# A change to a kernel

A Trainium2 kernel in Tile. Each change is traced through the code before it is run; then its result is given, and at the end why.

## The inputs

The reference program's inputs, by name, type and shape:

~~~text
x: float32 [128, 128, 256]
adj: float32 [128, 128, 128]
L0_gnn_w_se: float32 [3, 256]
L0_gnn_b_se: float32 [3]
L0_gnn_conv1_w: float32 [256, 256, 1]
L0_gnn_bn1_g: float32 [256]
L0_gnn_bn1_b: float32 [256]
L0_gnn_bn1_m: float32 [256]
L0_gnn_bn1_v: float32 [256]
L0_gnn_conv2_w: float32 [256, 256, 17]
L0_gnn_bn2_g: float32 [256]
L0_gnn_bn2_b: float32 [256]
L0_gnn_bn2_m: float32 [256]
L0_gnn_bn2_v: float32 [256]
L0_gnn_w_msg: float32 [256, 256]
L0_gnn_b_msg: float32 [256]
L0_gnn_w_ih: float32 [768, 512]
L0_gnn_b_ih: float32 [768]
L0_gnn_w_hh: float32 [768, 256]
L0_gnn_b_hh: float32 [768]
L1_gnn_W1: float32 [5, 256, 512]
L1_gnn_b1: float32 [5, 512]
L1_gnn_W2: float32 [5, 512, 256]
L1_gnn_b2: float32 [5, 256]
L1_gnn_fusion_w: float32 [5]
~~~

## The kernel

This version passes the check below. Parts that the changes do not touch are left out, as marked.

~~~python
from contextlib import ExitStack
import numpy as np
import concourse.bass as bass
import concourse.tile as tile
from concourse import mybir
from concourse._compat import with_exitstack
FP = mybir.dt.float32
AF = mybir.ActivationFunctionType
ALU = mybir.AluOpType
PSUM = bass.MemoryType.PSUM
DRAM = bass.MemoryType.DRAM
B, N, D = 128, 128, 256
TAPS, PAD = 17, 8
HID = 512
EPS = 1e-5
P = 128
GB = 4
NQ = B // GB
F = 80
OB = F - TAPS + 1
NB = N // OB
BG = P // NB
BQ = BG // GB
NBAT = B // BG
NF = F // 2 - 1
SB = 16
QS = SB // GB
NBLK = B // SB
GROUPS = [list(range(25)), list(range(9)), [0, 9, 10, 11, 12, 13, 14],
          [6, 7, 8, 12, 13, 14], [3, 4, 5, 9, 10, 11]]
NG = len(GROUPS)
SIZES = [len(g) for g in GROUPS]
OFFS = [sum(SIZES[:i]) for i in range(NG)]
NR = sum(SIZES)
NN = 25
RP = 64
WIDE = 32
def _runs():
    out = []
    for g, nodes in enumerate(GROUPS):
        i = 0
        while i < len(nodes):
            j = i
            while j + 1 < len(nodes) and nodes[j + 1] == nodes[j] + 1:
                j += 1
            out.append((OFFS[g] + i, nodes[i], j - i + 1))
            i = j + 1
    return out
# ... lines 49 to 74 left out
def _constants():
    row_node = [n for g in GROUPS for n in g]
    row_group = [i for i, g in enumerate(GROUPS) for _ in g]
    fwd, inv, tap = _fourier()
    parts = {
# ... lines 80 to 97 left out
    for j in range(GB):
        for role, factors in roles.items():
            for ch in range(3):
                k = WIDE * j + 3 * role + ch
                parts["sel"][ch, k] = 1
                parts["emb"][k] = np.array(factors).T.reshape(-1)
    for r, (n, g) in enumerate(zip(row_node, row_group)):
        for s in range(2):
            k = s * RP + r
# ... lines 107 to 115 left out
    at, o = {}, 0
    for name, a in parts.items():
        at[name] = (o, o + a.shape[1])
        o += a.shape[1]
    return np.concatenate(list(parts.values()), 1).astype(np.float32), at
CONSTS, CAT = _constants()
CFIRST = CAT["tap"][1]
VECS = [("bn1_g", 2), ("bn1_b", 2), ("bn1_m", 2), ("bn1_v", 2), ("bn2_g", 2), ("bn2_b", 2),
# ... lines 124 to 128 left out
NVEC = _o
class Lane:
    def __init__(self, programs, ahead=1, weight=1.0):
        self.waiting, self.ahead, self.weight = list(programs), ahead, weight
        self.running = []
        self.done = 0.0
    def fill(self, now):
        while self.waiting and len(self.running) < self.ahead:
            self.running.append([self.waiting.pop(0), now])
        return bool(self.running)
    def first(self):
        return min(self.running, key=lambda r: r[1])
class Order:
    def __init__(self):
        self.now = 0.0
    def run(self, *lanes, until=None):
        for lane in lanes:
            lane.done = 0.0
        while True:
            live = [lane for lane in lanes if lane.fill(self.now)]
            if not live or (until is not None and until not in live):
                return
            live.sort(key=lambda lane: lane.done / lane.weight)
            picks = [(lane, lane.first()) for lane in live]
            lane, r = next((p for p in picks if p[1][1] <= self.now),
                           min(picks, key=lambda p: p[1][1]))
            self.now = max(self.now, r[1])
            step = next(r[0], None)
            if step is None:
                lane.running.remove(r)
                continue
            self.now += step[0]
            lane.done += step[0]
            r[1] = self.now + step[1]
@with_exitstack
def kernel_body(ctx: ExitStack, tc: tile.TileContext, x, adj, consts, vecs, w_se, conv1_w,
                    conv2_w, w_msg, b_msg, w_ih, w_hh, W1, W2, b2, fusion_w, out):
    nc = tc.nc
    ctx.enter_context(tc.manual_schedule())
    dr = ctx.enter_context(tc.tile_pool(name="dr", bufs=1, space=DRAM))
    cp = ctx.enter_context(tc.tile_pool(name="cp", bufs=1))
    wp = ctx.enter_context(tc.tile_pool(name="wp", bufs=1))
    f2 = ctx.enter_context(tc.tile_pool(name="f2", bufs=2))
    pgat = ctx.enter_context(tc.tile_pool(name="pgat", bufs=3, space=PSUM))
    ptmp = ctx.enter_context(tc.tile_pool(name="ptmp", bufs=5, space=PSUM))
    hTd = [dr.tile([P, 2, 512], FP, name=f"hTd{q}") for q in range(NQ)]
    wfd = dr.tile([F, D, D], FP, name="wfd")
    xmd = [dr.tile([P, 2, 512], FP, name=f"xmd{q}") for q in range(NQ)]
    yd = [dr.tile([P, F, D], FP, name=f"yd{b}") for b in range(NBAT)]
    x1d = [dr.tile([SB, WIDE, D], FP, name=f"x1d{b}") for b in range(NBLK)]
    cst = cp.tile([P, CONSTS.shape[1]], FP, name="cst")
    nc.scalar.dma_start(out=cst[:, :CFIRST], in_=consts[:, :CFIRST])
    vec = cp.tile([P, NVEC], FP, name="vec")
    nc.scalar.dma_start(out=vec, in_=vecs)
    def c(name):
        a, b = CAT[name]
        return cst[:, a:b]
    def v(name, i=None):
        a, b = VAT[name]
        return vec[:, a:b] if i is None else vec[:, a + i:a + i + 1]
    ident = c("ident")
    fwd, inv = c("fwd"), c("inv")
    def weight(pool, src, shape, pattern, name, eng, **kw):
        t = pool.tile(shape, FP, name=name)
        eng.dma_start(out=t, in_=src.rearrange(pattern, p=P, **kw))
        return t
    wmsg = wp.tile([P, 2, D], FP, name="wmsg")
    bmsg = cp.tile([P, D], FP, name="bmsg")
    def load_late():
        nc.sync.dma_start(out=wse, in_=w_se.rearrange("(k p) o -> p k o", p=P))
        nc.sync.dma_start(out=cst[:, CFIRST:], in_=consts[:, CFIRST:])
        nc.sync.dma_start(out=wmsg, in_=w_msg.rearrange("(k p) o -> p k o", p=P))
        nc.sync.dma_start(out=bmsg, in_=b_msg.partition_broadcast(P))
    scl, sft = {}, {}
    brz = cp.tile([P, 4], FP, name="brz")
    wse9 = wp.tile([P, 2, WIDE], FP, name="wse9")
    embb = cp.tile([P, 4], FP, name="embb")
    emb = c("emb")
    def moments(src, tag):
        st = f2.tile([P, 4, 6], FP, tag=tag + "st", name="st")
        mv = f2.tile([P, 4, 2], FP, tag=tag + "mv", name="mv")
        rs = f2.tile([P, 4], FP, tag=tag + "rs", name="rs")
        for t in range(4):
            nc.vector.bn_stats(st[:, t], src[:, t])
            nc.vector.bn_aggr(mv[:, t], st[:, t])
        nc.vector.tensor_scalar(rs, mv[:, :, 1], EPS, None, op0=ALU.add)
        nc.gpsimd.tensor_tensor(rs, rs, c("mhalf")[:, :4], ALU.pow)
        return mv, rs
    def normalize(dst, src, mv, rs):
        for t in range(4):
            nc.vector.tensor_scalar(dst[:, t], src[:, t], mv[:, t, 0:1], rs[:, t:t + 1],
                                    op0=ALU.subtract, op1=ALU.mult)
    def fold():
        s = cp.tile([P, 4], FP, name="s_bn")
        t = cp.tile([P, 4], FP, name="t_bn")
        for i, bn in enumerate(("bn1", "bn2")):
            scl[bn], sft[bn] = s[:, 2 * i:2 * i + 2], t[:, 2 * i:2 * i + 2]
            nc.vector.tensor_scalar(scl[bn], v(bn + "_v"), EPS, None, op0=ALU.add)
        nc.gpsimd.tensor_tensor(s, s, c("mhalf")[:, :4], ALU.pow)
        MOM[0] = moments(XA[0], "a")
# ... lines 229 to 232 left out
        prow = ptmp.tile([P, 4, P], FP, tag="tmp", name="prow")
        wide = tw.tile([P, 4, P], FP, tag="wide", name="wide", bufs=1)
        for i, a in enumerate((scl["bn1"][:, 0:1], scl["bn1"][:, 1:2], sft["bn1"][:, 0:1],
                               sft["bn1"][:, 1:2])):
            nc.vector.tensor_copy(wide[:, i], a.to_broadcast([P, P]))
# ... lines 238 to 243 left out
    def fold_gates():
        wrz, wn, whn = LATE["wrz"], LATE["wn"], LATE["whn"]
        x_in = w_ih.rearrange("(a k p) o -> k p a o", a=2, k=2)
        for slot, (i, k) in ((0, (0, 0)), (1, (0, 1)), (3, (1, 1)), (4, (1, 0))):
            nc.sync.dma_start(out=wrz[:, slot, 0],
                              in_=w_hh[k * P:(k + 1) * P, i * D:(i + 1) * D])
            nc.sync.dma_start(out=wrz[:, slot, 1:], in_=x_in[k, :, :, i * D:(i + 1) * D])
            nc.sync.dma_start(out=wn[:, slot],
                              in_=x_in[k, :, :, 2 * D + i * P:2 * D + (i + 1) * P])
            yield 0.0, 8.0
        nc.sync.dma_start(out=whn, in_=w_hh[:, 2 * D:].rearrange("(k p) o -> p k o", p=P))
        for w in (wrz, wn):
            for dst, a, b, op in ((6, 0, 4, ALU.subtract), (4, 4, 3, ALU.add),
                                  (5, 4, 0, ALU.subtract), (2, 1, 5, ALU.subtract)):
                nc.gpsimd.tensor_tensor(w[:, dst], w[:, a], w[:, b], op)
                yield 0.0, 5.0
            nc.gpsimd.tensor_scalar(w[:, 3], w[:, 3], -1.0, None, op0=ALU.mult)
            yield 0.0, 5.0
    def fold_embedding():
        nc.vector.memset(wse9, 0.0)
        for role in range(3):
            nc.vector.tensor_copy(wse9[:, :, 3 * role:3 * role + 3], wse[:, :, :3])
        pbs = ptmp.tile([P, 512], FP, tag="tmp", name="pbs")
        nc.tensor.matmul(pbs[:, :1], c("sel"), v("b_se"), start=True, stop=True)
        bse = cp.tile([P, 1], FP, name="bse")
        nc.vector.tensor_copy(bse, pbs[:, :1])
        nc.vector.scalar_tensor_tensor(embb, emb[:, 4:8], bse, emb[:, 8:12],
                                       op0=ALU.mult, op1=ALU.add)
        yield 1.5, 0.0
    lab, turn = ExitStack(), []
    xf = lab.enter_context(tc.tile_pool(name="xf", bufs=1, side="right"))
    X = xf.tile([P, 2, F, P], FP, name="X")
    c1w = xf.tile([P, 2, D], FP, name="c1w")
    brow = xf.tile([P, D], FP, name="brow")
    LATE, XA, MOM = {}, {}, {}
    A_DONE, B_DONE, G_DONE, C_DONE = set(), set(), {-1}, set()
    def take_turn(name, bufs, **kw):
        while turn:
            turn.pop().close()
        turn.append(ExitStack())
        LATE[name] = turn[-1].enter_context(
            tc.tile_pool(name=name, bufs=bufs, side="right", **kw))
    def load_x(t, q):
        for j in range(GB):
            nc.sync.dma_start(out=t[j * WIDE:(j + 1) * WIDE],
                              in_=x[q * GB + j].rearrange("(t n) c -> n t c", n=WIDE))
    def load_xa(q):
        if q not in XA:
            XA[q] = LATE["ab"].tile([P, 4, D], FP, tag="xa", name=f"xa{q}", bufs=4)
            load_x(XA[q], q)
    def stage_a(q):
        ab = LATE["ab"]
        for n in range(q, min(q + 3, (q // BQ + 1) * BQ)):
            if n not in XA:
                load_xa(n)
                if n == q:
                    yield 0.0, 6.0
        if q not in MOM:
            MOM[q] = moments(XA[q], "a")
            yield 0.0, 3.0
            normalize(XA[q], XA[q], *MOM[q])
            yield 0.0, 2.0
        xn = XA[q]
        hT = ab.tile([P, 2, 512], FP, tag="hTa", name=f"hTa{q}")
        for cc in range(2):
            ph = ptmp.tile([P, 4, GB, WIDE], FP, tag="tmp", name=f"ph{q}_{cc}")
            for t in range(4):
                nc.tensor.transpose(ph[:, t].rearrange("p j n -> p (j n)"),
                                    xn[:, t, cc * P:(cc + 1) * P], ident)
            nc.scalar.activation(
                hT[:, cc].rearrange("p (j t n) -> p t j n", j=GB, t=4), ph, AF.Relu)
        yield 0.9, 2.4
        nc.gpsimd.dma_start(out=hTd[q], in_=hT)
        h1 = ab.tile([P, GB, D], FP, tag="h1", name=f"h1{q}")
        for h in range(2):
            pc = ptmp.tile([P, 2, D], FP, tag="tmp", name=f"pc{q}_{h}")
            for i in range(2):
                for k in range(2):
                    nc.tensor.matmul(pc[:, i], hT[:, k, (2 * h + i) * N:(2 * h + i + 1) * N],
                                     c1w[:, k], start=(k == 0), stop=(k == 1))
            s = slice(2 * h, 2 * h + 2)
            nc.vector.tensor_tensor(h1[:, s], pc, brow[:, None, :].to_broadcast([P, 2, D]),
                                    ALU.add)
            nc.scalar.activation(h1[:, s], h1[:, s], AF.Relu)
            yield 1.75, 2.0 * h
        for h in range(2):
            for k in range(2):
                pf = ptmp.tile([P, 2, D], FP, tag="tmp", name=f"pf{q}_{k}_{h}")
                for i in range(2):
                    nc.tensor.matmul(pf[:, i, :F * NB], h1[:, 2 * h + i, k * P:(k + 1) * P],
                                     fwd, start=True, stop=True)
                g0 = (q % BQ * GB + 2 * h) * NB
                dst = X[:, k, :, g0:g0 + 2 * NB].rearrange("p f (g b) -> p f g b", b=NB)
                src = pf[:, :, :F * NB].rearrange("p g (f b) -> p f g b", b=NB)
                if (k, h) == (0, 0):
                    nc.vector.tensor_copy(dst, src)
                else:
                    nc.scalar.activation(dst, src, AF.Copy)
            yield 1.1, 0.0
        A_DONE.add(q)
    mid = ExitStack()
    tw = mid.enter_context(tc.tile_pool(name="tw", bufs=2))
    wse = tw.tile([P, 2, 67], FP, tag="wse", name="wse", bufs=1)
    wts = []
    def load_taps(n, *engines):
        wt = tw.tile([P, 16, D], FP, tag="wt", name=f"wt{n}")
        src = conv2_w.rearrange("(r n i) t o -> n t r i o", r=4, n=4)[n]
        for r in range(4):
            engines[r % len(engines)].dma_start(out=wt[32 * r:32 * r + 16], in_=src[:16, r])
        engines[0].dma_start(out=wt[16::32], in_=src[16])
        wts.append(wt)
    def tap_weights():
        yield 0.0, 0.0
        for n in range(4):
            if n:
                if n < 3:
                    load_taps(n + 1, nc.sync, nc.gpsimd)
                if n == 1:
                    load_late()
            for m in range(8):
                if m % 2 == 0:
                    ws = tw.tile([P, 4, 4, D], FP, tag="ws", name=f"ws{n}_{m}")
                pws = [(pgat if r < 3 else ptmp).tile([P, 2, D], FP, tag="gat" if r < 3 else "tmp",
                                                      name=f"pw{n}_{m}_{r}") for r in range(4)]
                for r in range(4):
                    rows = slice(32 * r, 32 * r + TAPS)
                    nc.tensor.matmul(pws[r][:F], c("tap")[rows], wts[n][rows, 2 * m:2 * m + 2],
                                     start=True, stop=True)
                i = m % 2 * 2
                for r in range(4):
                    if r < 2 or (r == 2 and m % 2):
                        nc.scalar.activation(ws[:F, r, i:i + 2], pws[r][:F], AF.Copy)
                    else:
                        nc.vector.tensor_copy(ws[:F, r, i:i + 2], pws[r][:F])
                yield 0.9, 2.2
                if m % 2:
                    for r in range(4):
                        i0 = 64 * r + 16 * n + 2 * (m - 1)
                        nc.gpsimd.dma_start(out=wfd[:, i0:i0 + 4], in_=ws[:F, r])
        yield from fold_embedding()
        mid.close()
        wg = ctx.enter_context(tc.tile_pool(name="wg", bufs=1, reuse_waits="tile"))
        LATE["wrz"] = wg.tile([P, 7, 3, D], FP, name="wrz")
        LATE["wn"] = wg.tile([P, 7, 2, P], FP, name="wn")
        LATE["whn"] = wg.tile([P, 2, D], FP, name="whn")
        LATE["io"] = ctx.enter_context(tc.tile_pool(name="io", bufs=2, reuse_waits="tile"))
        LATE["fr"] = ctx.enter_context(tc.tile_pool(name="fr", bufs=1, reuse_waits="tile"))
    def stage_b(bat):
        while "wrz" not in LATE:
            yield 0.0, 0.5
        if bat == 0:
            yield 0.0, 10.0
        WF, xf = {}, LATE["xw"]
        def load_w(f):
            w = WF[f] = xf.tile([P, 2, 3, D], FP, tag="wf", name=f"wf{bat}_{f}", bufs=4)
            for k in range(2):
                nc.sync.dma_start(out=w[:, k, :2], in_=wfd[f::NF + 1, k * P:(k + 1) * P]
                                  .rearrange("s p o -> p s o"))
        XS = {}
        def add(f):
            XS[f] = xf.tile([P, 2, P], FP, tag="xs", name=f"xs{bat}_{f}", bufs=2)
            nc.gpsimd.tensor_tensor(XS[f], X[:, :, 2 * f], X[:, :, 2 * f + 1], ALU.add)
            nc.gpsimd.tensor_tensor(WF[f][:, :, 2], WF[f][:, :, 0], WF[f][:, :, 1], ALU.add)
        def product(ps, xk, f, s):
            for k in range(2):
                nc.tensor.matmul(ps, xk(k), WF[f][:, k, s], start=(k == 0), stop=(k == 1))
        for f in range(3):
            load_w(f)
        yield 0.0, 5.0
        late = None
        for f in range(NF + 1):
            if f + 3 <= NF:
                load_w(f + 3)
            if f < NF:
                add(f + 1)
            y = xf.tile([P, 2, D], FP, tag="y", name=f"y{bat}_{f}")
            pa = pgat.tile([P, 2, D], FP, tag="gat", name=f"pa{bat}_{f}")
            for s in range(2):
                product(pa[:, s], lambda k: X[:, k, 2 * f + (s if f == 0 else 1 - s)], f, s)
            if f == 0:
                nc.vector.tensor_copy(y, pa)
            else:
                pb = ptmp.tile([P, D], FP, tag="tmp", name=f"pb{bat}_{f}")
                xs = XS.pop(f)
                product(pb, lambda k: xs[:, k], f, 2)
                kk = xf.tile([P, D], FP, tag="kk", name=f"kk{bat}_{f}", bufs=2)
                nc.scalar.activation(kk, pb, AF.Copy)
                nc.vector.scalar_tensor_tensor(y, pa, 2.0, kk[:, None].to_broadcast([P, 2, D]),
                                               op0=ALU.mult, op1=ALU.subtract)
            WF.pop(f)
            if late is not None:
                nc.gpsimd.dma_start(out=yd[bat][:, 2 * f - 2:2 * f], in_=late)
            late = y
            yield 1.7 if f == 0 else 2.6, 1.0
        nc.gpsimd.dma_start(out=yd[bat][:, F - 2:F], in_=late)
        B_DONE.add(bat)
    IN, IN2, X1 = {}, {}, {}
    def load_n(q):
        hT = LATE["io"].tile([P, 2, 512], FP, tag="hT", name=f"hT{q}")
        nc.sync.dma_start(out=hT, in_=hTd[q])
        ad = LATE["io"].tile([P, GB, N], FP, tag="adj", name=f"adj{q}")
        nc.sync.dma_start(out=ad, in_=adj[q * GB:(q + 1) * GB].rearrange("b n m -> n b m"))
        return hT, ad
    TH, HT, TM = {}, {}, {}
    def sums(name, q, x, bufs=1):
        t = LATE["co"].tile([P, 4, D], FP, tag=name, name=f"{name}{q}", bufs=bufs)
        nc.vector.tensor_sub(t[:, 0], x[:, 0, D:], x[:, 0, :D])
        nc.vector.tensor_sub(t[:, 1], x[:, 1, D:], t[:, 0])
        nc.vector.tensor_sub(t[:, 2], x[:, 1, D:], x[:, 0, D:])
        nc.vector.tensor_sub(t[:, 3], t[:, 1], x[:, 1, :D])
        return t
    def load_yt(q, h):
        if q < NQ:
            IN2[q, h] = LATE["co"].tile([F, GB, D], FP, tag="yt", name=f"yt{q}_{h}", bufs=2)
            x0 = (q % BQ * 2 + h) * GB
            nc.sync.dma_start(out=IN2[q, h],
                              in_=yd[q // BQ][x0:x0 + GB].rearrange("x f c -> f x c"))
    def neighbours(q, hT, ad, xm):
        pse = ptmp.tile([P, 512], FP, tag="tmp", name=f"pse{q}")
        for k in range(2):
            for j in range(GB):
                nc.tensor.matmul(pse[j * WIDE:(j + 1) * WIDE, :N], wse9[:, k],
                                 hT[:, k, j * N:(j + 1) * N], start=(k == 0), stop=(k == 1))
        ef = LATE["fr"].tile([P, 4, N], FP, tag="ef", name=f"ef{q}")
        for i in range(4):
            if i % 2 == 0:
                nc.vector.tensor_scalar(ef[:, i], pse[:, :N], emb[:, i:i + 1], embb[:, i:i + 1],
                                        op0=ALU.mult, op1=ALU.add)
            else:
                nc.scalar.activation(ef[:, i], pse[:, :N], AF.Identity, scale=emb[:, i:i + 1],
                                     bias=embb[:, i:i + 1])
        lr = LATE["fr"].tile([P, 2, N], FP, tag="lr", name=f"lr{q}")
        nc.vector.tensor_tensor(lr, ef[:, 0::2], ef[:, 1::2], ALU.mult)
        yield 0.5, 0.0
        msgs = []
        for h in range(2):
            pm = ptmp.tile([P, 2, D], FP, tag="tmp", name=f"pm{q}_{h}")
            for i in range(2):
                j = 2 * h + i
                for k in range(2):
                    nc.tensor.matmul(pm[:, i], hT[:, k, j * N:(j + 1) * N], wmsg[:, k],
                                     start=(k == 0), stop=(k == 1))
            msg = LATE["fr"].tile([P, 2, D], FP, tag=f"msg{h}", name=f"msg{q}_{h}")
            nc.vector.tensor_tensor(msg, pm, bmsg[:, None, :].to_broadcast([P, 2, D]), ALU.add)
            nc.scalar.activation(msg, msg, AF.Relu)
            msgs.append(msg)
            yield 1.75, 0.0
        pds = [ptmp.tile([P, 2, N], FP, tag="tmp", name=f"pd{q}_{j}") for j in range(GB)]
        aT = LATE["fr"].tile([P, GB, N], FP, tag="aT", name=f"aT{q}")
        for j in range(GB):
            rows = slice(j * WIDE, (j + 1) * WIDE)
            nc.tensor.matmul(pds[j][:, 0], lr[rows, 0], lr[rows, 1], start=True, stop=True)
        for j in range(GB):
            nc.tensor.transpose(pds[j][:, 1], ad[:, j], ident)
        for j in range(GB):
            nc.scalar.activation(aT[:, j], pds[j][:, 0], AF.Exp)
            nc.vector.tensor_mul(aT[:, j], aT[:, j], pds[j][:, 1])
        yield 0.9, 3.0
        for h in range(2):
            px = ptmp.tile([P, 2, 2, N], FP, tag="tmp", name=f"px{q}_{h}")
            for i in range(2):
                for dc in range(2):
                    nc.tensor.matmul(px[:, dc, i], msgs[h][:, i, dc * P:(dc + 1) * P],
                                     aT[:, 2 * h + i], start=True, stop=True)
            nc.vector.tensor_copy(xm[:, :, h * 256:(h + 1) * 256],
                                  px.rearrange("p d i n -> p d (i n)"))
            yield 0.9, 0.0
    def early(q):
        while q not in A_DONE:
            yield 0.0, 0.5
        if q not in IN:
            IN[q] = load_n(q)
            yield 0.0, 6.0
        hT, ad = IN.pop(q)
        if q + 1 < NQ and q + 1 in A_DONE:
            IN[q + 1] = load_n(q + 1)
        xm = LATE["fr"].tile([P, 2, 512], FP, tag="xnmp", name=f"xnmp{q}", bufs=2)
        yield from neighbours(q, hT, ad, xm)
        nc.gpsimd.dma_start(out=xmd[q], in_=xm)
    def stage_n(q):
        hT = LATE["io"].tile([P, 2, 512], FP, tag="hT", name=f"hTc{q}")
        nc.sync.dma_start(out=hT, in_=hTd[q])
        xm = LATE["fr"].tile([P, 2, 512], FP, tag="xnmp", name=f"xms{q}", bufs=2)
        nc.sync.dma_start(out=xm, in_=xmd[q])
        yield 0.0, 7.0
        HT[q] = hT
        TM[q] = sums("tm", q, xm, bufs=2)
        IN[q] = hT, xm
    def stage_c(q):
        while not (q - 1 in G_DONE and q in IN):
            yield 0.0, 0.5
        (hT, xm), tm = IN.pop(q), TM.pop(q)
        if (q, 0) not in IN2:
            load_yt(q, 0)
            load_yt(q, 1)
            yield 0.0, 6.0
        fr = LATE["co"]
        th = TH.pop(q) if q in TH else sums("th", q, hT)
        xi = fr.tile([P, GB, D], FP, tag="tc", name=f"xi{q}")
        for h in range(2):
            yt = IN2.pop((q, h))
            pi = ptmp.tile([P, 2, D], FP, tag="tmp", name=f"pi{q}_{h}")
            for b in range(2):
# ... lines 547 to 551 left out
        xc = fr.tile([P, 2, 512], FP, tag="xc", name=f"xc{q}")
        def turn_back():
            for h in range(2):
                s = slice(h * D, (h + 1) * D)
                pc = ptmp.tile([P, 2, D], FP, tag="tmp", name=f"pc{q}_{h}")
                for co in range(2):
                    for i in range(2):
                        nc.tensor.transpose(pc[:, co, i * P:(i + 1) * P],
                                            xi[:, 2 * h + i, co * P:(co + 1) * P], ident)
                for co in range(2):
                    nc.vector.scalar_tensor_tensor(xc[:, co, s], pc[:, co],
                                                   scl["bn2"][:, co:co + 1], hT[:, co, s],
                                                   op0=ALU.mult, op1=ALU.add)
                    nc.scalar.activation(xc[:, co, s], xc[:, co, s], AF.Relu,
                                         bias=sft["bn2"][:, co:co + 1])
        wrz, wn, whn = LATE["wrz"], LATE["wn"], LATE["whn"]
        def factor(i, x, t):
            return ((x[:, 0, :D], x[:, 1, :D], x[:, 1, D:])[i] if i < 3
                    else t[:, (3, 0, 1, 2)[i - 3]])
        def part(ps, w, i, xs, first, last):
            n = [(m, o) for o in xs for m in range(w.shape[3] // P)]
            for j, (m, (k, x, t)) in enumerate(n):
                nc.tensor.matmul(ps[:, m], w[:, i, k, m * P:(m + 1) * P], factor(i, x, t),
                                 start=first and j == 0, stop=last and j == len(n) - 1)
        def product(w, i, xs):
            ps = bank(w, i)
            part(ps, w, i, xs, True, True)
            return ps
        def bank(w, i):
            return pgat.tile([P, w.shape[3] // P, D], FP, tag="gat", name=f"p{w.shape[3]}{q}_{i}")
        def sigmoid(dst, src, b):
            for m in range(2):
                nc.scalar.activation(dst[:, m], src[:, m], AF.Sigmoid, bias=brz[:, b + m:b + m + 1])
        xs = [(0, hT, None), (2, xm, None), (1, xc, None)]
        r = fr.tile([P, 2, 512], FP, tag="r", name=f"r{q}")
        u2 = fr.tile([P, 2, D], FP, tag="u2", name=f"u2{q}")
        u3 = fr.tile([P, 2, D], FP, tag="u3", name=f"u3{q}")
# ... lines 589 to 605 left out
        yield 0.87, 0.0
        xs = [(0, hT, th), (2, xm, tm), (1, xc, tcs)]
        nc.vector.tensor_tensor(u2, u2, product(wrz, 5, xs), ALU.add)
        nc.vector.tensor_add(r2, r2, u2)
# ... lines 610 to 613 left out
        yield 2.6, 0.0
        while q and q - 1 not in C_DONE:
            yield 0.0, 0.5
        z = fr.tile([P, 2, 512], FP, tag="z", name=f"z{q}")
# ... lines 618 to 622 left out
        xt = fr.tile([P, 4, D], FP, tag="xt", name=f"xt{q}")
# ... lines 624 to 627 left out
        for dc in range(2):
            pg = pgat.tile([P, 512], FP, tag="gat", name=f"pg{q}_{dc}")
            for k in range(2):
                nc.tensor.matmul(pg, whn[:, k, dc * P:(dc + 1) * P], hT[:, k],
                                 start=(k == 0), stop=(k == 1))
            nc.vector.scalar_tensor_tensor(r[:, dc], pg, v("b_hh", 4 + dc), r[:, dc],
                                           op0=ALU.add, op1=ALU.mult)
            if dc and q + 1 in HT:
                TH[q + 1] = sums("th", q + 1, HT.pop(q + 1))
            yield 1.75, 0.0
        xs = [(1, xm, tm), (0, xc, tcs)]
        u2 = fr.tile([P, 2, D], FP, tag="u2", name=f"v2{q}")
        u3 = fr.tile([P, 1, D], FP, tag="u3", name=f"v3{q}")
# ... lines 641 to 661 left out
        for dc in (1, 0):
            nc.scalar.activation(r[:, dc], r[:, dc], AF.Tanh, bias=v("b_ih", 4 + dc))
            d = fr.tile([P, 512], FP, tag=f"u{2 + dc}", name=f"d{q}_{dc}")
            nc.gpsimd.tensor_sub(d, hT[:, dc], r[:, dc])
            nc.gpsimd.tensor_mul(d, d, z[:, dc])
            pat = "p (j t n) -> p t j n"
# ... lines 668 to 671 left out
        yield 0.87, 11.0
        direct = X1.get(q // QS)
        for h in range(2):
            po = ptmp.tile([P, 2, D], FP, tag="tmp", name=f"po{q}_{h}")
            for i in range(2):
                t = 2 * h + i
                for dc in (1, 0):
                    nc.tensor.transpose(po[:, i, dc * P:(dc + 1) * P],
                                        z[:, dc, t * P:(t + 1) * P], ident)
            if h == 0 and direct is not None:
                nc.vector.tensor_add(direct[:, q % QS], xt[:, 0], po[:, 0])
                nc.vector.tensor_add(xt[:, 1], xt[:, 1], po[:, 1])
            else:
                nc.vector.tensor_add(xt[:, 2 * h:2 * h + 2], xt[:, 2 * h:2 * h + 2], po)
        yield 0.9, 1.5
        for j in range(GB):
            rows = xt[j * WIDE:(j + 1) * WIDE]
            g = q * GB + j
            if direct is None:
                nc.gpsimd.dma_start(out=x1d[g // SB][g % SB], in_=rows[:, 0])
            nc.gpsimd.dma_start(out=out[g, WIDE:].rearrange("(t n) c -> n t c", n=WIDE),
                                in_=rows[:, 1:4])
        C_DONE.add(q)
    S, B1_DONE, P_DONE, Y_DONE = {}, set(), set(), set()
    def setup_1():
        pool = S["pool"] = ctx.enter_context(
            tc.tile_pool(name="l1", bufs=1, side="right", reuse_waits="tile"))
        S["pool2"] = ctx.enter_context(
            tc.tile_pool(name="l2", bufs=2, side="right", reuse_waits="tile"))
        b2s = pool.tile([NG, D], FP, name="b2s")
        nc.sync.dma_start(out=b2s, in_=b2)
        fus = pool.tile([P, NG], FP, name="fus")
        nc.sync.dma_start(out=fus, in_=fusion_w.partition_broadcast(P))
        for n in range(2):
            load_w1(n)
        S["w2"] = weight(pool, W2, [P, 5, 4, D], "g (k p) o -> p g k o", "w2", nc.sync)
        S["ac"] = [pool.tile([P, SB // 2, RP], FP, name=f"ac{i}") for i in range(2)]
        r4 = S["r4"] = [pool.tile([P, QS, GB, NR], FP, name=f"r4{i}") for i in range(2)]
        S["yz"] = pool.tile([P, 2, SB, RP], FP, name="yz")
        S["b1"] = pool.tile([NN, SB, RP], FP, name="b1")
        for t in (*r4, S["yz"], S["b1"]):
            nc.gpsimd.memset(t, 0.0)
        yield 0.0, 12.0
        fmx = pool.tile([P, 1], FP, name="fmx")
        nc.vector.reduce_max(fmx, fus, axis=mybir.AxisListType.X)
        nc.vector.tensor_scalar(fus, fus, fmx, None, op0=ALU.subtract)
        nc.scalar.activation(fus, fus, AF.Exp)
        fsm = pool.tile([P, 1], FP, name="fsm")
        nc.vector.reduce_sum(fsm, fus, axis=mybir.AxisListType.X)
        nc.vector.reciprocal(fsm, fsm)
        nc.vector.tensor_scalar(fus, fus, fsm, None, op0=ALU.mult)
        nc.vector.tensor_mul(fus, fus, c("grp"))
        wrow = pool.tile([P, 1], FP, name="wrow")
        nc.vector.reduce_sum(wrow, fus, axis=mybir.AxisListType.X)
        s2w = S["s2w"] = pool.tile([P, 2 * WIDE], FP, name="s2w")
        nc.vector.tensor_scalar(s2w, c("s2"), wrow, None, op0=ALU.mult)
        b2row = S["b2row"] = pool.tile([P, D], FP, name="b2row")
        pb2 = ptmp.tile([P, 512], FP, tag="tmp", name="pb2")
        nc.tensor.matmul(pb2[:, :D], c("grpt")[:NG], b2s, start=True, stop=True)
        nc.vector.tensor_copy(b2row, pb2[:, :D])
        last = NBLK - 1
        X1[last] = S["pool2"].tile([P, QS, D], FP, tag="x1l", name=f"x1_{last}", bufs=1)
        P_DONE.add(-1)
        B1_DONE.add(-1)
        Y_DONE.add(-1)
        yield 0.5, 0.0
    def load_w1(n):
        if n < NBLK * NG:
            S["w1", n] = S["pool"].tile([P, 2, HID], FP, tag="w1", name=f"w1_{n}", bufs=2)
            nc.sync.dma_start(out=S["w1", n], in_=W1[n % NG].rearrange("(k p) o -> p k o", p=P))
    def rows_of_x(blk, wait=True):
        ready = all(q in C_DONE for q in range(blk * QS, (blk + 1) * QS))
        if blk in S or not (wait or ready and blk - 1 in Y_DONE):
            return
        while not (all(q in C_DONE for q in range(blk * QS, (blk + 1) * QS))
                   and blk - 1 in Y_DONE):
            yield 0.0, 0.5
        if blk not in X1:
            load_x1(blk)
            yield 0.0, 6.0
        pool2 = S["pool2"]
        x1h = S[blk] = pool2.tile([P, QS, D], FP, tag="x1h", name=f"x1h{blk}", bufs=1)
        normalize(x1h, X1[blk], *moments(X1[blk], "b"))
        nc.gpsimd.tensor_scalar(x1h, x1h, 0.0, None, op0=ALU.max)
        yield 0.0, 8.0 if wait else 0.0
    def load_x1(blk):
        X1[blk] = S["pool2"].tile([P, QS, D], FP, tag="x1", name=f"x1_{blk}")
        for j in range(GB):
            nc.sync.dma_start(out=X1[blk][j * WIDE:(j + 1) * WIDE],
                              in_=x1d[blk].rearrange("(q j) n c -> j n q c", j=GB)[j])
    def prepare(blk):
        while not (blk - 1 in P_DONE and blk - 2 in {-2, *B1_DONE}):
            yield 0.0, 1.0
        pool, pool2, b1 = S["pool"], S["pool2"], S["b1"]
        ac, r4 = S["ac"][blk % 2], S["r4"][blk % 2]
        aj = pool2.tile([NN, SB, NN], FP, tag="aj", name=f"aj{blk}")
        nc.sync.dma_start(out=aj, in_=adj[blk * SB:(blk + 1) * SB, :NN, :NN]
                          .rearrange("b n m -> n b m"))
        if blk not in X1 and all(q in C_DONE for q in range(blk * QS, (blk + 1) * QS)):
            load_x1(blk)
        yield 0.0, 4.0
        for r, n, w in _runs():
            nc.gpsimd.tensor_tensor(b1[:, :, r:r + w], aj[:, :, n:n + w],
                                    ident[:NN, None, n:n + w].to_broadcast([NN, SB, w]),
                                    ALU.add)
        dg = pool2.tile([NN, SB, NG], FP, tag="dg", name=f"dg{blk}")
# ... lines 778 to 781 left out
        pa = ptmp.tile([P, SB // 2, RP], FP, tag="tmp", name=f"pa{blk}")
        for p in range(SB // 2):
            nc.tensor.matmul(pa[:, p], b1[:, 2 * p:2 * p + 2, :].rearrange("n s r -> n (s r)"),
                             c("et")[:NN, :RP], start=True, stop=True)
        nc.vector.tensor_mul(ac, pa, c("same")[:, None, :].to_broadcast([P, SB // 2, RP]))
        pdg = ptmp.tile([P, SB // 2, 2, NG], FP, tag="tmp", name=f"pdg{blk}")
        nc.tensor.matmul(pdg.rearrange("p a s g -> p (a s g)"), c("et")[:NN],
                         dg.rearrange("n b g -> n (b g)"), start=True, stop=True)
        dsel = pool.tile([P, SB // 2, 2 * NG], FP, tag="dsel", name=f"dsel{blk}")
        nc.vector.tensor_mul(dsel, pdg.rearrange("p a s g -> p a (s g)"),
                             c("sgrp")[:, None, :].to_broadcast([P, SB // 2, 2 * NG]))
        dm = pool.tile([P, SB // 2], FP, tag="dm", name=f"dm{blk}")
        zo = pool.tile([P, SB // 2], FP, tag="zo", name=f"zo{blk}")
        nc.vector.reduce_sum(dm, dsel, axis=mybir.AxisListType.X)
        nc.vector.tensor_scalar(zo, dm, 0.0, None, op0=ALU.is_equal)
        nc.vector.tensor_add(dm, zo, dm)
        nc.gpsimd.tensor_tensor(dm, dm, c("mhalf"), ALU.pow)
# ... lines 799 to 801 left out
        yield from rows_of_x(blk, wait=False)
        dd = pool.tile([P, SB // 2, RP], FP, tag="dd", name=f"dd{blk}")
        nc.vector.tensor_mul(dd, c("diag")[:, None, :].to_broadcast([P, SB // 2, RP]),
                             dm[:, :, None].to_broadcast([P, SB // 2, RP]))
        nc.vector.tensor_mul(ac, ac, dm[:, :, None].to_broadcast([P, SB // 2, RP]))
        yield 0.0, 6.0
        pg = ptmp.tile([P, SB // 2, RP], FP, tag="tmp", name=f"pg{blk}")
# ... lines 809 to 811 left out
        pr4 = ptmp.tile([P, QS, 2, RP], FP, tag="tmp", name=f"pr4{blk}")
# ... lines 813 to 820 left out
    def block(blk):
        while not (blk in P_DONE and blk - 1 in B1_DONE):
            yield 0.0, 0.5
        pool, yz, b2row, s2w = S["pool"], S["yz"], S["b2row"], S["s2w"]
        w2, ac, r4 = S["w2"], S["ac"][blk % 2], S["r4"][blk % 2]
        x1, x1h = X1.pop(blk), S.pop(blk)
        for q in range(QS):
            py = ptmp.tile([P, 2, GB, NR], FP, tag="tmp", name=f"py{blk}_{q}")
# ... lines 829 to 832 left out
            nc.scalar.activation(yz[:, 1, q * GB:(q + 1) * GB, :NR], py[:, 1], AF.Copy)
            yield 0.75, 0.0 if q < QS - 1 else 2.4
        Y_DONE.add(blk)
        hs = {}
        def first(g):
            n, o = SIZES[g], OFFS[g]
            w1 = S.pop(("w1", blk * NG + g))
            hh = hs[g] = pool.tile([P, 4, SB, n], FP, tag="hh0" if g == 0 else "hh",
                                   name=f"hh{blk}_{g}", bufs=1 if g == 0 else 2)
            for m in range(4):
                ph = ptmp.tile([P, SB, n], FP, tag="tmp", name=f"ph1{blk}_{g}_{m}")
                for k in range(2):
                    nc.tensor.matmul(ph, w1[:, k, m * P:(m + 1) * P],
                                     yz[:, k, :, o:o + n], start=(k == 0), stop=(k == 1))
                nc.scalar.activation(hh[:, m], ph, AF.Relu, bias=v("b1", g * 4 + m))
        def second(g):
            n, o = SIZES[g], OFFS[g]
            for cc in range(2):
                pz = ptmp.tile([P, SB, n], FP, tag="tmp", name=f"pz1{blk}_{g}_{cc}")
                for m in range(4):
                    nc.tensor.matmul(pz, w2[:, g, m, cc * P:(cc + 1) * P], hs[g][:, m],
                                     start=(m == 0), stop=(m == 3))
                nc.vector.tensor_copy(yz[:, cc, :, o:o + n], pz)
        for g in range(NG + 1):
            if g < NG:
                first(g)
                yield 5.5 if g == 0 else 1.95, 0.0
            if g:
                second(g - 1)
                yield 5.5 if g == 1 else 1.95, 0.0 if g < NG else 1.0
            if g < NG:
                load_w1(blk * NG + g + 2)
        zts = {}
        def turn(q):
            pz = ptmp.tile([P, 2, D], FP, tag="tmp", name=f"pzt{blk}_{q}")
            for a in range(2):
                for cc in range(2):
                    b0 = q * GB + 2 * a
                    nc.tensor.transpose(
                        pz[:, a, cc * P:(cc + 1) * P],
                        yz[:, cc, b0:b0 + 2, :].rearrange("p s r -> p (s r)"), ident)
            zt = zts[q] = pool.tile([P, 2, D], FP, tag="zt", name=f"zt{blk}_{q}", bufs=3)
            nc.scalar.activation(zt, pz, AF.Copy)
        def gather(q):
            zt = zts[q]
            pg2 = ptmp.tile([P, 2, D], FP, tag="tmp", name=f"pg2{blk}_{q}")
            for a in range(2):
                for s in range(2):
                    rows = slice(s * RP, (s + 1) * RP)
                    nc.tensor.matmul(pg2[rows, a], ac[rows, 2 * q + a], zt[rows, a],
                                     start=True, stop=True)
            nc.vector.tensor_tensor(zt, pg2, b2row[:, None, :].to_broadcast([P, 2, D]), ALU.add)
            nc.scalar.activation(zt, zt, AF.Relu)
        def fuse(q):
            zt = zts.pop(q)
            pf = ptmp.tile([P, D], FP, tag="tmp", name=f"pfu{blk}_{q}")
            for a in range(2):
                nc.tensor.matmul(pf[a * 2 * WIDE:(a + 1) * 2 * WIDE], s2w, zt[:, a],
                                 start=True, stop=True)
            nc.vector.tensor_add(x1[:, q], x1[:, q], pf)
# ... lines 893 to 898 left out
        for j in range(GB):
            nc.gpsimd.dma_start(
                out=out[blk * SB:(blk + 1) * SB, :WIDE].rearrange("(q j) n c -> j n q c", j=GB)[j],
                in_=x1[j * WIDE:(j + 1) * WIDE])
    order = Order()
    take_turn("ab", 2)
    load_xa(0)
    load_taps(0, nc.sync, nc.gpsimd, nc.scalar)
    nc.scalar.dma_start(out=c1w, in_=conv1_w.rearrange("(k p) o -> p k o", p=P))
    load_xa(1)
    fold()
    load_taps(1, nc.sync, nc.gpsimd)
    beside = Lane([tap_weights()] + [early(q) for q in range(NQ)])
    gates = Lane([fold_gates()], weight=0.5)
    for bat, (during_a, during_b) in enumerate(((0.66, 0.6), (0.4, 1.0))):
        if bat:
            take_turn("ab", 2, reuse_waits="tile")
        begin = Lane([stage_a(q) for q in range(bat * BQ, (bat + 1) * BQ)], ahead=2)
        beside.weight = during_a
        order.run(begin, beside, *[gates] * bat, until=begin)
        take_turn("xw", 3, reuse_waits="tile")
        products = Lane([stage_b(bat)])
        beside.weight = during_b
        order.run(products, beside, *[gates] * bat, until=None if bat else products)
    turn.pop().close()
    lab.close()
    LATE["co"] = ctx.enter_context(tc.tile_pool(name="co", bufs=1, reuse_waits="tile"))
    groups = Lane([stage(q) for q in range(NQ) for stage in (stage_n, stage_c)], ahead=2)
    second = [setup_1()] + [part(blk) for blk in range(NBLK) for part in (prepare, block)]
    order.run(groups, Lane(second, ahead=2, weight=0.36))
def _columns(a):
    return a.reshape(-1, P).T
def kernel(**inputs):
    import concourse.bacc as _bacc
    from concourse.bass_utils import run_bass_kernel_spmd as _run
    i0 = {k[len("L0_gnn_"):]: np.asarray(a) for k, a in inputs.items() if k.startswith("L0_gnn_")}
    i1 = {k[len("L1_gnn_"):]: np.asarray(a) for k, a in inputs.items() if k.startswith("L1_gnn_")}
    w_se = np.zeros((D, 67), np.float32)
    vecs = np.zeros((P, NVEC), np.float32)
    for n, _ in VECS:
        a, b = VAT[n]
        if n == "b_se":
            for k in (0, 32, 64):
                vecs[k:k + 3, a] = i0[n]
                w_se[:, k:k + 3] = i0["w_se"].T
        else:
            vecs[:, a:b] = _columns((i0[n] if n in i0 else i1[n]).reshape(-1))
    arrays = {
        "x": np.asarray(inputs["x"]), "adj": np.asarray(inputs["adj"]), "consts": CONSTS,
        "vecs": vecs, "w_se": w_se, "conv1_w": i0["conv1_w"][:, :, 0].T,
        "conv2_w": i0["conv2_w"].transpose(1, 2, 0), "w_msg": i0["w_msg"].T, "b_msg": i0["b_msg"],
        "w_ih": i0["w_ih"].T, "w_hh": i0["w_hh"].T, "W1": i1["W1"], "W2": i1["W2"],
        "b2": i1["b2"], "fusion_w": i1["fusion_w"],
    }
    arrays = {f"in_{k}": np.ascontiguousarray(a) for k, a in arrays.items()}
    nc = _bacc.Bacc("TRN2", target_bir_lowering=False, num_devices=1)
    args = [nc.dram_tensor(k, a.shape, mybir.dt.from_np(a.dtype), kind="ExternalInput").ap()
            for k, a in arrays.items()]
    args.append(nc.dram_tensor("out", (B, N, D), FP, kind="ExternalOutput").ap())
    with tile.TileContext(nc) as tc:
        kernel_body(tc, *args)
    r = _run(nc, [arrays], core_ids=[0])
    return r.results[0]["out"]
~~~

## The check

Each version is built for the chip and then run in the instruction-level simulator with its race detector on. The run must end, and the outputs must be finite and agree with the reference within bounds. A version can fail by a data race, a semaphore race, a deadlock, NaN or inf, wrong values, a read of memory that it has not written, or a refusal by the build. The simulator fills memory that was never written with NaN and refuses most reads of bytes that still belong to an earlier tile. Tile gives a tile its slot at its first write; tiles of one tag take their slots in the order in which the code first writes them, while other ready work may be reordered; a deadlock over slots is found when the kernel is built.

## Change 1, to the kernel above

~~~diff
--- before.py
+++ after.py
@@ -159,6 +159,9 @@
                 continue
             self.now += step[0]
             lane.done += step[0]
+            if not step[0] and len(live) > 1:
+                lane.done = max(lane.done, lane.weight * min(other.done / other.weight
+                                                             for other in live if other is not lane))
             r[1] = self.now + step[1]
 @with_exitstack
 def kernel_body(ctx: ExitStack, tc: tile.TileContext, x, adj, consts, vecs, w_se, conv1_w,
@@ -293,7 +296,7 @@
             load_x(XA[q], q)
     def stage_a(q):
         ab = LATE["ab"]
-        for n in range(q, min(q + 3, (q // BQ + 1) * BQ)):
+        for n in range(q, min(q + 2, (q // BQ + 1) * BQ)):
             if n not in XA:
                 load_xa(n)
                 if n == q:
@@ -303,6 +306,8 @@
             yield 0.0, 3.0
             normalize(XA[q], XA[q], *MOM[q])
             yield 0.0, 2.0
+        while q - 2 >= q // BQ * BQ and q - 2 not in A_DONE:
+            yield 0.0, 0.5
         xn = XA[q]
         hT = ab.tile([P, 2, 512], FP, tag="hTa", name=f"hTa{q}")
         for cc in range(2):
@@ -341,7 +346,7 @@
                     nc.scalar.activation(dst, src, AF.Copy)
             yield 1.1, 0.0
         A_DONE.add(q)
-    mid = ExitStack()
+    mid, near = ExitStack(), ExitStack()
     tw = mid.enter_context(tc.tile_pool(name="tw", bufs=2))
     wse = tw.tile([P, 2, 67], FP, tag="wse", name="wse", bufs=1)
     wts = []
@@ -386,8 +391,8 @@
         LATE["wrz"] = wg.tile([P, 7, 3, D], FP, name="wrz")
         LATE["wn"] = wg.tile([P, 7, 2, P], FP, name="wn")
         LATE["whn"] = wg.tile([P, 2, D], FP, name="whn")
-        LATE["io"] = ctx.enter_context(tc.tile_pool(name="io", bufs=2, reuse_waits="tile"))
-        LATE["fr"] = ctx.enter_context(tc.tile_pool(name="fr", bufs=1, reuse_waits="tile"))
+        LATE["io"] = near.enter_context(tc.tile_pool(name="io", bufs=2, reuse_waits="tile"))
+        LATE["fr"] = near.enter_context(tc.tile_pool(name="fr", bufs=1, reuse_waits="tile"))
     def stage_b(bat):
         while "wrz" not in LATE:
             yield 0.0, 0.5
@@ -437,7 +442,7 @@
             yield 1.7 if f == 0 else 2.6, 1.0
         nc.gpsimd.dma_start(out=yd[bat][:, F - 2:F], in_=late)
         B_DONE.add(bat)
-    IN, IN2, X1 = {}, {}, {}
+    EN, IN, IN2, X1, E_DONE = {}, {}, {}, {}, set()
     def load_n(q):
         hT = LATE["io"].tile([P, 2, 512], FP, tag="hT", name=f"hT{q}")
         nc.sync.dma_start(out=hT, in_=hTd[q])
@@ -511,19 +516,20 @@
     def early(q):
         while q not in A_DONE:
             yield 0.0, 0.5
-        if q not in IN:
-            IN[q] = load_n(q)
+        if q not in EN:
+            EN[q] = load_n(q)
             yield 0.0, 6.0
-        hT, ad = IN.pop(q)
+        hT, ad = EN.pop(q)
         if q + 1 < NQ and q + 1 in A_DONE:
-            IN[q + 1] = load_n(q + 1)
+            EN[q + 1] = load_n(q + 1)
         xm = LATE["fr"].tile([P, 2, 512], FP, tag="xnmp", name=f"xnmp{q}", bufs=2)
         yield from neighbours(q, hT, ad, xm)
         nc.gpsimd.dma_start(out=xmd[q], in_=xm)
+        E_DONE.add(q)
     def stage_n(q):
-        hT = LATE["io"].tile([P, 2, 512], FP, tag="hT", name=f"hTc{q}")
+        hT = LATE["co"].tile([P, 2, 512], FP, tag="hT", name=f"hTc{q}", bufs=2)
         nc.sync.dma_start(out=hT, in_=hTd[q])
-        xm = LATE["fr"].tile([P, 2, 512], FP, tag="xnmp", name=f"xms{q}", bufs=2)
+        xm = LATE["co"].tile([P, 2, 512], FP, tag="xm", name=f"xm{q}", bufs=2)
         nc.sync.dma_start(out=xm, in_=xmd[q])
         yield 0.0, 7.0
         HT[q] = hT
@@ -694,10 +700,13 @@
         C_DONE.add(q)
     S, B1_DONE, P_DONE, Y_DONE = {}, set(), set(), set()
     def setup_1():
+        while len(E_DONE) < NQ:
+            yield 0.0, 1.0
+        near.close()
         pool = S["pool"] = ctx.enter_context(
-            tc.tile_pool(name="l1", bufs=1, side="right", reuse_waits="tile"))
+            tc.tile_pool(name="l1", bufs=1, reuse_waits="tile"))
         S["pool2"] = ctx.enter_context(
-            tc.tile_pool(name="l2", bufs=2, side="right", reuse_waits="tile"))
+            tc.tile_pool(name="l2", bufs=2, reuse_waits="tile"))
         b2s = pool.tile([NG, D], FP, name="b2s")
         nc.sync.dma_start(out=b2s, in_=b2)
         fus = pool.tile([P, NG], FP, name="fus")
@@ -910,22 +919,23 @@
     load_taps(1, nc.sync, nc.gpsimd)
     beside = Lane([tap_weights()] + [early(q) for q in range(NQ)])
     gates = Lane([fold_gates()], weight=0.5)
-    for bat, (during_a, during_b) in enumerate(((0.66, 0.6), (0.4, 1.0))):
+    for bat, (during_a, during_b) in enumerate(((0.66, 0.5), (0.2, 0.65))):
         if bat:
             take_turn("ab", 2, reuse_waits="tile")
-        begin = Lane([stage_a(q) for q in range(bat * BQ, (bat + 1) * BQ)], ahead=2)
+        begin = Lane([stage_a(q) for q in range(bat * BQ, (bat + 1) * BQ)], ahead=3)
         beside.weight = during_a
         order.run(begin, beside, *[gates] * bat, until=begin)
         take_turn("xw", 3, reuse_waits="tile")
         products = Lane([stage_b(bat)])
         beside.weight = during_b
-        order.run(products, beside, *[gates] * bat, until=None if bat else products)
+        order.run(products, beside, *[gates] * bat, until=products)
     turn.pop().close()
     lab.close()
-    LATE["co"] = ctx.enter_context(tc.tile_pool(name="co", bufs=1, reuse_waits="tile"))
+    LATE["co"] = ctx.enter_context(tc.tile_pool(name="co", bufs=1, side="right", reuse_waits="tile"))
     groups = Lane([stage(q) for q in range(NQ) for stage in (stage_n, stage_c)], ahead=2)
     second = [setup_1()] + [part(blk) for blk in range(NBLK) for part in (prepare, block)]
-    order.run(groups, Lane(second, ahead=2, weight=0.36))
+    beside.weight = 0.5
+    order.run(groups, beside, Lane(second, ahead=2, weight=0.36))
 def _columns(a):
     return a.reshape(-1, P).T
 def kernel(**inputs):
~~~

### Trace

**Step 1. Hunks in order.**
- `Order.run`: after a zero-cost step, `lane.done` is raised to the lowest normalised `done` among the other live lanes.
- `stage_a`: prefetch range falls from q+3 to q+2 (tag `xa`, 4 slots). A poll on `A_DONE` for q-2 comes before `hTa` and `h1`.
- `near`: a new ExitStack that owns `io` and `fr`.
- `EN` replaces `IN` in `early`; `E_DONE` is added.
- `stage_n`: `hT` and `xm` move to pool `co`, 2 slots each.
- `setup_1`: polls `E_DONE`, closes `near`, opens `l1` and `l2` on the left.
- Driver: new weights, `ahead=3` for `begin`, `until=products` in both batches, `co` on the right, `beside` added to the last run.

**Step 2. Scheduler hunk.** Can a lane starve? `gates` yields only zero cost, so its `done` follows the minimum of the others. When the lowest other lane does paid work, `gates` becomes the lowest, and it is picked when its time arrives. Its delays are 4·8 + 10·5 = 82. Batch 1 has at least 16·6.6 ≈ 106 of `stage_a` cost and 1.7 + 39·2.6 ≈ 103 of `stage_b` cost. So `gates` finishes although the second run now stops at `until=products`. Closed.

**Step 3. `xa`, `hTa`, `h1` with three programs.** With 16, 17 and 18 live, the `xa` tiles are 16 to 19: four slots. Tile 20 is loaded by `stage_a(19)`, which starts only after a program ends, by which time the transposes of 16 are already written in the code. For `hTa` and `h1`, two slots each, q=18 polls until 16 is in `A_DONE`. These tags are covered by the new `while`.

**Step 4. What else is held between yields in `stage_a`?** Before the new `while` stand these lines:

`MOM[q] = moments(XA[q], "a")`, `yield 0.0, 3.0`, `normalize(XA[q], XA[q], *MOM[q])`.

`moments` takes `st`, `mv` and `rs` from `f2`, opened with `bufs=2`, under tags `ast`, `amv`, `ars`. `mv` and `rs` stay live across the yield, because `normalize` reads `mv[:, t, 0:1]` and `rs[:, t:t + 1]`. How many programs can sit at that yield together?

**Step 5. Batch 0 by hand.** `fold` sets `MOM[0]`. `stage_a(0)` therefore skips the whole `if q not in MOM` body, normalize included, and reads `xn` directly. Part of `fold` is left out, so whether its normalize is there is not printed. Programs 1 and 2 then find tiles 1 and 2 in `XA`, call `moments` and yield 3.0. If `fold` has used up tile 0's statistics, two sets are live. Program 3 starts only after 0 ends, when 1 and 2 are due for normalize. No certain fault here.

**Step 6. Batch 1 by hand.** `take_turn("ab", 2, ...)` opens a fresh pool, and none of 16 to 18 is in `XA` or `MOM`, since prefetch stops at `(q // BQ + 1) * BQ`. `fill` with `ahead=3` starts 16, 17 and 18 at one time T. All lanes have `done` 0 and `begin` is first in the list, so the stable sort puts it first.
- 16: `load_xa(16)`, yield 0.0, 6.0; due T+6.
- 17: not in `XA`, because 16 yielded before n=17; loads 17; due T+6.
- 18: likewise; due T+6.

Once `now` reaches T+6, `begin` is still at the lowest ratio. A raise brings it at most level with the minimum, and a tie goes to `begin`.
- 16: `moments`, due now+3.
- 17: `load_xa(18)` is skipped, `moments`, due now+3.
- 18: loads 19, `moments`, due now+3.

All three cost 0, so `now` does not move. The first `normalize`, that of 16, is written at now+3.

**Step 7. Slots.** The code order is mv16, mv17, mv18, then the reads of mv16. Tag `amv` has two slots. mv18's first write, `nc.vector.bn_aggr(mv[:, t], st[:, t])`, needs the slot of mv16. That slot is released after mv16's last reader, `normalize(16)`, which runs on the Vector engine and is traced after the aggregation. The Trainium skill describes the Vector queue as strict FIFO. `bn_aggr` for 18 would wait for a normalize behind it in the same queue. `rs18` in `ars` waits on `rs16` the same way.

Does the new poll prevent it? `while q - 2 >= ... and q - 2 not in A_DONE` stands after `moments` and normalize, so no. Could reordering free it? The body enters `tc.manual_schedule()`, which suggests the written order holds; a scheduler that let normalize(16) go past the stalled write would escape.

With the former `ahead=2`, only 16 and 17 reached the yield together: two sets for two slots.

**Step 8. `xmd` before `stage_n`.** `stage_n(q)` reads `xmd[q]` with no test on `E_DONE`. Could it precede `early(q)`? Beside work is about 30 for taps and 32·6.65 ≈ 213 for `early`. The shares before the last run are 0.66·106 + 0.5·103 + 0.2·106 + 0.65·103 ≈ 210. About 35 remain, the last five or so groups, while `stage_n` begins at 0. At weight 0.5 they end after about 70 of group cost, long before group 27. Unguarded, but not reached on these numbers.

**Step 9. Pools.** `near` holds the topmost left pools, `io` and `fr`; `near.close()` comes after all 32 `early` programs, and `l1`, `l2` take that place with `reuse_waits`. `co` opens on the right after `lab.close()`. `near` gives back 12 + 17 = 29 KiB and `co` grows by 16 KiB, so the final peak shrinks. `stage_n` writes `hT` and `xm` by DMA before `sums` reads them. Closed.

**Step 10. Weighing.** The fault met first is the three live `amv`/`ars` tiles on two slots at the start of batch 1, which the scheduler arithmetic makes definite in code order. The forecast is a slot deadlock found at build; the remaining doubt is whether scheduling may move the normalize ahead. The `xmd` order is a distant second.

Verdict before the run: it deadlocks (chance of passing: 23 in 100).

### Result

The version deadlocked.

~~~text
DeadlockException: Deadlock detected!
Tile mv_3478 (needed by I-3481, InstBNStatsAggregate from kernel.py::216) is waiting for a slot of tag 'amv' of pool 'f2' (bufs=2); all of that tag's slots are held by mv_3447, mv_3460.
Tile xa20_3664 (needed by I-3665, InstDMACopy from kernel.py::291) is waiting for a slot of tag 'xa' of pool 'ab' (bufs=4); all of that tag's slots are held by xa16_3386, xa17_3391, xa18_3396, xa19_3472.
If the tiles on a line above must be live at the same time, raise bufs= for their tag or give some of them another tag.
  line 968, in kernel: with tile.TileContext(nc) as tc:
~~~

## Trying a fix

Steps 6 and 7 found it: mv_3447 and mv_3460 are the sets of 16 and 17, and mv_3478 is that of 18 on tag 'amv' (bufs=2). The xa20_3664 line follows from it. Polling before moments() leaves two sets live without another slot.

~~~diff
--- before.py
+++ after.py
@@ -302,4 +302,6 @@
                 if n == q:
                     yield 0.0, 6.0
+        while q - 2 >= q // BQ * BQ and q - 2 not in A_DONE:
+            yield 0.0, 0.5
         if q not in MOM:
             MOM[q] = moments(XA[q], "a")
@@ -307,6 +309,4 @@
             normalize(XA[q], XA[q], *MOM[q])
             yield 0.0, 2.0
-        while q - 2 >= q // BQ * BQ and q - 2 not in A_DONE:
-            yield 0.0, 0.5
         xn = XA[q]
         hT = ab.tile([P, 2, 512], FP, tag="hTa", name=f"hTa{q}")
~~~

Past the poll, at most one even and one odd program is live, so ast, amv, ars, hTa and h1 each need two slots. The third program still loads its xa tile ahead, within four slots, and no space is added. The written order shifts slightly, while xmd keeps its wide margin. The remaining risk is a hidden fault in the last run, where near closes and the pools change sides. Chance of passing: 85 in 100.

The patched version passed the check.

The run confirms that moving the poll removes the slot deadlock, in the check only, as the patched version was not run on a chip. It cures the fault, but gives up the third program's statistics and normalize ahead; a third slot for `amv` and `ars` might keep them, at the price of space. The forecast's "ast, [...] each need two slots" is false for `ast`: `st` is last read before the yield, so in written order one would do. `stage_n` still lacks an `E_DONE` test.

## Why change 1 failed

With `ahead=3`, programs 16, 17 and 18 each wrote their statistics before the `normalize` of 16 was written in the code. The third `mv` found both slots of `amv` held, and the first of them comes free only after that `normalize`. The rule lets other ready work be reordered, but the message shows that here the `normalize` was not moved ahead of the waiting write. Before the change, `ahead=2` held at most two programs between `moments` and `normalize`, and so at most two sets for the two slots of `f2`.

On a chip. The build stops while the instructions are being ordered, so no program exists and nothing reaches a chip.

The trace in hindsight. Step 7 decided it. The result settles its doubt: the scheduler did not move `normalize(16)` past the stalled write.

In step 9, both the 16 KiB by which `co` grows and the 29 KiB that `near` gives back recount from the printed tile shapes.

Step 5 leaned on left-out lines of `fold`, and said so. Step 8's missing `E_DONE` test stands in the patched version too, which moves only the poll; it passed, so in that run the order held, without a guard.

Step 8's 6.65 per `early` is slightly low: its yields in `neighbours` sum to 0.5 + 3.5 + 0.9 + 1.8 = 6.7, so 32 of them cost about 214, and about 35 still remain for the last run.

To carry over. When a lane's `ahead` is raised, count for every tag the tiles a stage keeps live across each yield, including tags of pools outside the stage such as `f2`, and check that the poll stands before the first write of every tag whose live tiles it has to bound, or that the tag has slots enough without it.
